# Attention stage regrouped into nine one-bank score tiles, with four score slots, three probability buffers and a new schedule for bias chunks and outputs

A Trainium2 kernel in raw Bass, reviewed for correctness before it was run.

## The reference

~~~python
import numpy as np
import jax
import jax.numpy as jnp
def _softmax(x, axis=-1):
    return jax.nn.softmax(x, axis=axis)
def _gelu(x):
    return jax.nn.gelu(x, approximate=True)
def _silu(x):
    return jax.nn.silu(x)
def _sigmoid(x):
    return jax.nn.sigmoid(x)
def _layernorm(x, axis=-1, eps=1e-05):
    m = jnp.mean(x, axis=axis, keepdims=True)
    v = jnp.var(x, axis=axis, keepdims=True)
    return (x - m) / jnp.sqrt(v + eps)
def _scatter_add(tgt, idx, src, axis=0):
    return tgt.at[idx].add(src)
def _segment_sum(src, seg, n):
    return jax.ops.segment_sum(src, seg, n)
kernel_name = 'mk_sandwich_d1_jaxref_r8_26acef'
def setup_inputs(seed: int=0):
    np.random.seed(seed)
    _w = jnp.asarray
    def _L0_attn_setup():
        import jax, jax.numpy as jnp
        import numpy as np
        B, S, E, H, P = (2, 256, 128, 16, 256)
        HD = E // H
        key = jax.random.key(seed)
        ks = jax.random.split(key, 10)
        std = E ** (-0.5)
        x = jax.random.normal(ks[0], (B, S, E), jnp.float32)
        Wq = jax.random.normal(ks[1], (E, E), jnp.float32) * std
        Wk = jax.random.normal(ks[2], (E, E), jnp.float32) * std
        Wv = jax.random.normal(ks[3], (E, E), jnp.float32) * std
        Wo = jax.random.normal(ks[4], (E, E), jnp.float32) * std
        rel_key = jax.random.normal(ks[5], (P, HD), jnp.float32) * 0.02
        z = jnp.zeros((E,), jnp.float32)
        return {'x': x, 'Wq': Wq, 'bq': z, 'Wk': Wk, 'bk': z, 'Wv': Wv, 'bv': z, 'Wo': Wo, 'bo': z, 'rel_key': rel_key}
    _L0_attn_in = _L0_attn_setup()
    def _L0_ffn_setup():
        import jax, jax.numpy as jnp
        import numpy as np
        D_IN, D_HID = (128, 512)
        def _ternary(key, shape):
            return jax.random.randint(key, shape, -1, 2).astype(jnp.float32)
        def _tlin(x, w, s):
            return jnp.einsum('bsi,oi->bso', x, w) * s
        key = jax.random.key(seed)
        ks = jax.random.split(key, 12)
        inv = lambda fan: 1.0 / np.sqrt(fan).astype(np.float32)
        return {'x': jax.random.normal(ks[0], (4, 256, D_IN), dtype=jnp.float32), 'w1_w': _ternary(ks[1], (D_HID, D_IN)), 'w1_s': jax.random.uniform(ks[2], (D_HID,), dtype=jnp.float32) * inv(D_IN), 'w2_w': _ternary(ks[3], (D_HID, D_IN)), 'w2_s': jax.random.uniform(ks[4], (D_HID,), dtype=jnp.float32) * inv(D_IN), 'h1_w': _ternary(ks[5], (D_HID, D_HID)), 'h1_s': jax.random.uniform(ks[6], (D_HID,), dtype=jnp.float32) * inv(D_HID), 'h2_w': _ternary(ks[7], (D_HID, D_HID)), 'h2_s': jax.random.uniform(ks[8], (D_HID,), dtype=jnp.float32) * inv(D_HID), 'w3_w': _ternary(ks[9], (D_IN, D_HID)), 'w3_s': jax.random.uniform(ks[10], (D_IN,), dtype=jnp.float32) * inv(D_HID)}
    _L0_ffn_in = _L0_ffn_setup()
    _d = {'L0_attn_x': _L0_attn_in['x'], 'L0_attn_Wq': _L0_attn_in['Wq'], 'L0_attn_bq': _L0_attn_in['bq'], 'L0_attn_Wk': _L0_attn_in['Wk'], 'L0_attn_bk': _L0_attn_in['bk'], 'L0_attn_Wv': _L0_attn_in['Wv'], 'L0_attn_bv': _L0_attn_in['bv'], 'L0_attn_Wo': _L0_attn_in['Wo'], 'L0_attn_bo': _L0_attn_in['bo'], 'L0_attn_rel_key': _L0_attn_in['rel_key'], 'L0_ffn_w1_w': _L0_ffn_in['w1_w'], 'L0_ffn_w1_s': _L0_ffn_in['w1_s'], 'L0_ffn_w2_w': _L0_ffn_in['w2_w'], 'L0_ffn_w2_s': _L0_ffn_in['w2_s'], 'L0_ffn_h1_w': _L0_ffn_in['h1_w'], 'L0_ffn_h1_s': _L0_ffn_in['h1_s'], 'L0_ffn_h2_w': _L0_ffn_in['h2_w'], 'L0_ffn_h2_s': _L0_ffn_in['h2_s'], 'L0_ffn_w3_w': _L0_ffn_in['w3_w'], 'L0_ffn_w3_s': _L0_ffn_in['w3_s']}
    _x0 = _d['L0_attn_x']
    _d['L0_attn_x'] = jax.random.normal(jax.random.fold_in(jax.random.key(seed), 1), (4, 1024, 128), dtype=_x0.dtype)
    del _x0
    return _d
def reference(L0_attn_x, L0_attn_Wq, L0_attn_bq, L0_attn_Wk, L0_attn_bk, L0_attn_Wv, L0_attn_bv, L0_attn_Wo, L0_attn_bo, L0_attn_rel_key, L0_ffn_w1_w, L0_ffn_w1_s, L0_ffn_w2_w, L0_ffn_w2_s, L0_ffn_h1_w, L0_ffn_h1_s, L0_ffn_h2_w, L0_ffn_h2_s, L0_ffn_w3_w, L0_ffn_w3_s):
    def _L0_attn_ref(x, Wq, bq, Wk, bk, Wv, bv, Wo, bo, rel_key):
        import jax, jax.numpy as jnp
        import numpy as np
        B, S, E, H, P = (2, 256, 128, 16, 256)
        HD = E // H
        b, s, e = x.shape
        p, hd = rel_key.shape
        h = e // hd
        scale = hd ** (-0.5)
        def split_heads(t):
            return t.reshape(b, s, h, hd).transpose(0, 2, 1, 3)
        q = split_heads(x @ Wq + bq)
        k = split_heads(x @ Wk + bk)
        v = split_heads(x @ Wv + bv)
        scores = jnp.einsum('bhid,bhjd->bhij', q, k)
        rel = jnp.einsum('bhid,pd->bhip', q, rel_key)
        i = jnp.arange(s)[:, None]
        j = jnp.arange(s)[None, :]
        rel_idx = jnp.clip(j - i + p - 1, 0, p - 1)
        bias = jnp.take_along_axis(rel, jnp.broadcast_to(rel_idx[None, None], (b, h, s, s)), axis=3)
        causal = j <= i
        logits = jnp.where(causal[None, None], (scores + bias) * scale, -jnp.inf)
        attn = jax.nn.softmax(logits, axis=-1)
        out = jnp.einsum('bhij,bhjd->bhid', attn, v)
        out = out.transpose(0, 2, 1, 3).reshape(b, s, e)
        return out @ Wo + bo
    def _L0_ffn_ref(x, w1_w, w1_s, w2_w, w2_s, h1_w, h1_s, h2_w, h2_s, w3_w, w3_s):
        import jax, jax.numpy as jnp
        import numpy as np
        D_IN, D_HID = (128, 512)
        def _ternary(key, shape):
            return jax.random.randint(key, shape, -1, 2).astype(jnp.float32)
        def _tlin(x, w, s):
            return jnp.einsum('bsi,oi->bso', x, w) * s
        h = jax.nn.silu(_tlin(x, w1_w, w1_s)) * _tlin(x, w2_w, w2_s)
        h = jax.nn.gelu(_tlin(h, h1_w, h1_s), approximate=False)
        h = jax.nn.gelu(_tlin(h, h2_w, h2_s), approximate=False)
        return _tlin(h, w3_w, w3_s)
    x = L0_attn_x
    x = x + _layernorm(_L0_attn_ref(_layernorm(x, axis=-1), L0_attn_Wq, L0_attn_bq, L0_attn_Wk, L0_attn_bk, L0_attn_Wv, L0_attn_bv, L0_attn_Wo, L0_attn_bo, L0_attn_rel_key), axis=-1)
    x = x + _layernorm(_L0_ffn_ref(_layernorm(x, axis=-1), L0_ffn_w1_w, L0_ffn_w1_s, L0_ffn_w2_w, L0_ffn_w2_s, L0_ffn_h1_w, L0_ffn_h1_s, L0_ffn_h2_w, L0_ffn_h2_s, L0_ffn_w3_w, L0_ffn_w3_s), axis=-1)
    return x
_drawn_inputs = setup_inputs
def setup_inputs(seed=0):
    import zlib
    import numpy as np
    out = dict(_drawn_inputs(seed))
    spreads = {'L0_attn_bq': (0.0, 0.1),
     'L0_attn_bk': (0.0, 0.8),
     'L0_attn_bv': (0.0, 0.1),
     'L0_attn_bo': (0.0, 0.1)}
    factors = {'L0_attn_rel_key': 7.261}
    for name, (base, spread) in spreads.items():
        noise = np.random.default_rng([zlib.crc32(name.encode()), seed]).standard_normal(out[name].shape)
        drawn = base * np.exp(spread * noise) if base else spread * noise
        out[name] = jnp.asarray(drawn.astype(out[name].dtype))
    for name, factor in factors.items():
        out[name] = (out[name] * factor).astype(out[name].dtype)
    return out
~~~

## The kernel before

This version passed the check below.

Parts that the change does not touch are left out, as marked.

~~~python
import concourse.bass as bass
from concourse import mybir
from contextlib import ExitStack
F32 = mybir.dt.float32
F32R = mybir.dt.float32r
BF16 = mybir.dt.bfloat16
ALU = mybir.AluOpType
ACT = mybir.ActivationFunctionType
AX = mybir.AxisListType
B, S, E = 4, 1024, 128
HD, H = 8, 16
P = 256
HID = 512
TOK = B * S
BLK = 128
NB = S // BLK
HG = 4
UNITS = B * H // HG
PARTS = 3
ROWS = PARTS * PARTS * HD
KROWS = 96
EPS = 1e-5
SCALE = float(HD) ** -0.5
MASKED = -1.0e30
GROUPS = [(0,), (1, 7), (2, 6), (3, 5), (4,)]
NG = len(GROUPS)
STEPS = NG * HG
RCH = 16
CHUNKS = 2 * BLK // RCH
HALF = CHUNKS // 2
QB = HG * NB
BG = H // HG
UNIT_QK = PARTS * HD * HG * S
KINDS = 3
BIASCOLS = QB * KINDS * BLK
FC = 512
NC = S // FC
NT = FC // 128
NZ = 4
HC = HID // 128
def is_first(u):
    return isinstance(u, int) and u == 0
def ap(handle, offset, dims):
    return bass.AP(handle, offset, dims)
def wait_alone(eng, sem, value, passed):
    eng.wait_ge(sem, value)
    eng.sem_inc(passed, 1)
def turns(eng, n, body):
    body(0, True)
    with eng.Fori(1, n) as i:
        body(i, False)
# ... lines 52 to 55 left out
def build(nc, ctx, x, Wq, bq, Wk, bk, Wv, bv, Wo, bo, rel, w1, s1, w2, s2, h1, sh1, h2, sh2, w3, s3, out):
    def sb(name, shape, dt=F32, where=ctx):
        return where.enter_context(nc.sbuf_tensor(name, shape, dt))
    def ps(name, shape, where=ctx):
        return where.enter_context(nc.psum_tensor(name, shape, F32))
    def sem(name):
        return ctx.enter_context(nc.semaphore(name))
    q_dram = nc.dram_tensor("q_dram", [UNITS, PARTS, HD, HG, S], BF16, kind="Internal")
    k_dram = nc.dram_tensor("k_dram", [UNITS, HD, PARTS, HG, S], BF16, kind="Internal")
    m_dram = nc.dram_tensor("m_dram", [UNITS, PARTS, HG, S], BF16, kind="Internal")
    v_dram = nc.dram_tensor("v_dram", [B, BG, 128, NB, HG, 32], F32, kind="Internal")
    g_dram = nc.dram_tensor("g_dram", [HD, PARTS, P], BF16, kind="Internal")
    gx_dram = nc.dram_tensor("gx_dram", [HD, 2], F32, kind="Internal")
    ident = sb("ident", [128, 128])
    rel_w = sb("rel_w", [KROWS, P + BLK], BF16)
    o_all = sb("o_all", [128, UNITS * NB * 32])
    one = ExitStack()
    wq_sb, wk_sb, wv_sb = (sb(n, [128, 128], F32, one) for n in ("wq_sb", "wk_sb", "wv_sb"))
# ... lines 74 to 96 left out
    pone = ExitStack()
    p_tr, p_q, p_k, p_v = (ps(n, [128, S], pone) for n in ("p_tr", "p_q", "p_k", "p_v"))
    s_alone = sem("s_alone")
    s_par = sem("s_par")
# ... lines 101 to 118 left out
    LNS = 5
    PRT = 14
    with nc.Block() as block:
        @block.sync
        def _(sp):
            for dst, src in ((wq_sb[:, :], Wq), (wk_sb[:, :], Wk), (wv_sb[:, :], Wv),
# ... lines 125 to 128 left out
                             (rel_t[:, :], ap(rel.tensor, 0, [[1, HD], [HD, P]]))):
                sp.dma_start(dst, src).then_inc(s_par, 16)
            sp.dma_start(xin[:, :, :], ap(x.tensor, 0, [[E, 128], [128 * E, NB], [1, E]])).then_inc(s_xin, 16)
            sp.wait_ge(s_gs, 8)
            sp.dma_start(g_dram.ap(), rel_p[:, :, :]).then_inc(s_gst, 16)
# ... lines 134 to 138 left out
            sp.dma_start(rel_w[0:ROWS, P:P + BLK],
                         ap(g_dram, 0, [[0, PARTS], [P, HD * PARTS], [1, BLK]])).then_inc(s_rw, 16)
            sp.wait_ge(s_rw, 32)
            def batch(b, first):
                sp.wait_ge(s_xh, b + 1)
                nxt = (b + 1) % B
                sp.dma_start(xin[:, :, :], ap(x.tensor, nxt * (S * E), [[E, 128], [128 * E, NB], [1, E]])).then_inc(s_xin, 16)
                sp.wait_ge(s_vst, b + 1)
                for g in range(BG):
# ... lines 148 to 185 left out
        def _(dve):
            dve.wait_ge(s_par, 8 * 16)
            nc.vector.tensor_tensor(kb_c[:, :], bk_c[:, :], r0_c[:, :], ALU.add).then_inc(s_gs, 1)
            nc.vector.tensor_scalar(rel_s[:, :], rel_t[:, :], rel_t[:, 0:1], None, ALU.subtract).then_inc(s_gs, 1)
            dve.wait_ge(s_gs, 2)
            nc.vector.tensor_reduce(out=gx[:, 0:1], in_=rel_s[:, :], op=ALU.max, axis=AX.X).then_inc(s_gs, 1)
            nc.vector.tensor_reduce(out=gx[:, 1:2], in_=rel_s[:, :], op=ALU.min, axis=AX.X).then_inc(s_gs, 1)
            nc.vector.tensor_copy(rel_p[:, 0, :], rel_s[:, :]).then_inc(s_gs, 1)
            dve.wait_ge(s_gs, 5)
# ... lines 195 to 201 left out
            def batch(b, first):
# ... lines 203 to 214 left out
                ln_wait(2)
                nc.vector.tensor_scalar(var_e[:, :], mv[:, :, 1], EPS, None, ALU.add).then_inc(s_ln, 1)
                dve.wait_ge(s_std, b + 1)
                nc.vector.reciprocal(rstd[:, :], std[:, :]).then_inc(s_ln, 1)
                ln_wait(4)
                nc.vector.scalar_tensor_tensor(out=nmr[:, :], in0=mv[:, :, 0], scalar=-1.0, in1=rstd[:, :],
                                               op0=ALU.mult, op1=ALU.mult).then_inc(s_ln, 1)
                ln_wait(5)
                if not first:
# ... lines 224 to 229 left out
                nc.vector.tensor_reduce(out=k_ext[:, 0:1], in_=kf[:, :], op=ALU.max, axis=AX.X).then_inc(s_part, 1)
                nc.vector.tensor_reduce(out=k_ext[:, 1:2], in_=kf[:, :], op=ALU.min, axis=AX.X).then_inc(s_part, 1)
                dve.wait_ge(s_qf, b + 1)
                nc.vector.tensor_scalar(q_pos[:, :], qf[:, :], 0.0, None, ALU.max).then_inc(s_part, 1)
                nc.vector.tensor_scalar(q_neg[:, :], qf[:, :], 0.0, None, ALU.min).then_inc(s_part, 1)
                part_wait(2)
                nc.vector.tensor_tensor(k_ext[:, :], k_ext[:, :], g_ext[:, :], ALU.add).then_inc(s_part, 1)
                part_wait(5)
                for e in range(2):
# ... lines 239 to 243 left out
                nc.vector.tensor_tensor(v_st[:, :, :, 0:HD], p_v[:, :].rearrange("p (n h d) -> p n h d", n=NB, h=H),
                                        bv_b[:, :, :].rearrange("p n (h d) -> p n h d", h=H), ALU.add).then_inc(s_vst, 1)
                dve.wait_ge(s_hi, b * 6 + 2)
                nc.vector.tensor_tensor(q_rest[:, :], qf[:, :], q_parts[:, 0, :], ALU.subtract).then_inc(s_part, 1)
# ... lines 248 to 265 left out
        def _(act):
            act.wait_ge(s_gs, 1)
            act.wait_ge(s_par, 8 * 16)
            def batch(b, first):
# ... lines 270 to 278 left out
                if not first:
                    act.wait_ge(s_part, b * PRT)
                nc.scalar.activation(qf[:, :], p_q[:, :], ACT.Identity, bias=bq_c[:, 0:1]).then_inc(s_qf, 1)
                act.wait_ge(s_k, b + 1)
                nc.scalar.activation(kf[:, :], p_k[:, :], ACT.Identity, bias=kb_c[:, 0:1]).then_inc(s_kf, 1)
                if not first:
                    act.wait_ge(s_qst, b * (16 * PARTS * BG))
# ... lines 286 to 295 left out
                for j in range(2):
                    act.wait_ge(s_u, b * 2 + j + 1)
                    last = nc.scalar.activation(m_neg[:, j * 512:(j + 1) * 512], p_tr[0:H, j * 512:(j + 1) * 512],
                                                ACT.Identity, scale=-1.0)
                    last.then_inc(s_hi, 1)
            turns(act, B, batch)
        @block.tensor
        def _(pe):
            pe.wait_ge(s_par, 8 * 16)
            pe.wait_ge(s_pool, 8)
            def batch(b, first):
# ... lines 307 to 309 left out
                for t in range(NB):
                    last = nc.tensor.transpose(p_tr[:, t * 128:(t + 1) * 128], xh[:, t, :], ident[:, :])
                    if t % 4 == 3:
                        last.then_inc(s_tr, 1)
# ... lines 314 to 316 left out
                for j in range(2):
                    last = nc.tensor.matmul(p_q[:, j * 512:(j + 1) * 512], wq_sb[:, :], xT[:, j * 512:(j + 1) * 512],
                                            start=True, stop=True)
                last.then_inc(s_q, 1)
                if not first:
                    pe.wait_ge(s_kf, b)
                for j in range(2):
                    last = nc.tensor.matmul(p_k[:, j * 512:(j + 1) * 512], wk_sb[:, :], xT[:, j * 512:(j + 1) * 512],
                                            start=True, stop=True)
                last.then_inc(s_k, 1)
                if not first:
                    pe.wait_ge(s_vst, b)
                for t in range(NB):
                    last = nc.tensor.matmul(p_v[:, t * 128:(t + 1) * 128], xT[:, t * 128:(t + 1) * 128], wv_sb[:, :],
                                            start=True, stop=True)
                last.then_inc(s_v, 1)
                pe.wait_ge(s_part, b * PRT + 6)
                for j in range(2):
                    c = slice(j * 512, (j + 1) * 512)
                    nc.tensor.matmul(p_tr[0:H, c], k_sel[:, 0, :], q_pos[:, c], start=True, stop=False)
                    nc.tensor.matmul(p_tr[0:H, c], k_sel[:, 1, :], q_neg[:, c], start=False, stop=True).then_inc(s_u, 1)
            turns(pe, B, batch)
    pone.close()
    one.close()
    two = ExitStack()
    q_sb = [sb(f"q_sb{p}", [KROWS, HG * S], BF16, two) for p in range(2)]
    k_sb = [sb(f"k_sb{p}", [KROWS, HG * S], BF16, two) for p in range(2)]
    v_sb = [sb(f"v_sb{p}", [128, NB, HG * 32], F32, two) for p in range(2)]
    bias = [sb(f"bias{p}", [128, BIASCOLS + 512], F32, two) for p in range(2)]
    probs = [sb(f"probs{p}", [128, HG, 1024], F32, two) for p in range(2)]
    o_raw = sb("o_raw", [128, S], F32, two)
    o_rcp = sb("o_rcp", [128, QB], F32, two)
    ptwo = ExitStack()
    p_s = [ps(f"p_s{p}", [128, 1024], ptwo) for p in range(2)]
    p_o = ps("p_o", [128, S], ptwo)
    p_b = [ps(f"p_b{p}", [128, 512], ptwo) for p in range(2)]
    t_alone = sem("t_alone")
    t_ones = sem("t_ones")
    t_q = [sem(f"t_q{p}") for p in range(2)]
    t_k = [sem(f"t_k{p}") for p in range(2)]
    t_v = [sem(f"t_v{p}") for p in range(2)]
    t_s = sem("t_s")
    t_add = sem("t_add")
    t_exp = sem("t_exp")
    t_pv = sem("t_pv")
    t_bmm = sem("t_bmm")
    t_bev = sem("t_bev")
    t_beva = sem("t_beva")
    t_far = sem("t_far")
    t_near = sem("t_near")
    t_oraw = sem("t_oraw")
    t_otr = sem("t_otr")
    t_rcp = sem("t_rcp")
    t_o = sem("t_o")
    ACT_CH = set(range(HALF, HALF + 4))
    NDVE = CHUNKS - len(ACT_CH)
    def dve_count(c):
        return sum(1 for k in range(c + 1) if k not in ACT_CH)
    def act_count(c):
        return sum(1 for k in range(c + 1) if k in ACT_CH)
    def tile_cols(g):
        col, got = 0, []
        for j in GROUPS[g]:
            got.append((j, col, NB - j))
            col += (NB - j) * BLK
        return got
    def pv_pieces(g):
        got = []
        for j, col, _ in tile_cols(g):
            i = j * BLK
            while i < S:
                end = min(S, (i // 512 + 1) * 512)
                got.append((j, col + i - j * BLK, i, end))
                i = end
        return got
    def bias_q(buf, kind, c):
        r = (c % HALF) * RCH
        return bias[buf][:, 0:BIASCOLS].rearrange("p (q k r) -> p k q r", k=KINDS, r=BLK)[:, kind, :, r:r + RCH]
    with nc.Block() as block:
        @block.sync
        def _(sp):
            def load_qk(u, p):
                sp.dma_start(q_sb[p][0:ROWS, :], ap(q_dram, u * UNIT_QK,
                             [[HG * S, PARTS * HD], [0, PARTS], [1, HG * S]])).then_inc(t_q[p], 16)
                sp.dma_start(q_sb[p][ROWS:ROWS + PARTS, :], ap(m_dram, u * (HG * PARTS * S),
                             [[HG * S, PARTS], [1, HG * S]])).then_inc(t_q[p], 16)
                sp.dma_start(k_sb[p][0:ROWS, :], ap(k_dram, u * UNIT_QK,
                             [[0, PARTS], [HG * S, PARTS * HD], [1, HG * S]])).then_inc(t_k[p], 16)
            def load_v(u, p):
                sp.dma_start(v_sb[p][:, :, :], ap(v_dram, u * (128 * NB * HG * 32),
                             [[NB * HG * 32, 128], [HG * 32, NB], [1, HG * 32]])).then_inc(t_v[p], 16)
            sp.wait_ge(t_ones, 4)
            for p in range(2):
                load_qk(p, p)
                load_v(p, p)
            with sp.Fori(0, UNITS // 2 - 1) as i:
                for p in range(2):
                    sp.wait_ge(t_s, i * (2 * STEPS) + (p + 1) * STEPS)
                    load_qk(i * 2 + p + 2, p)
                    sp.wait_ge(t_pv, i * (2 * NG) + (p + 1) * NG)
                    load_v(i * 2 + p + 2, p)
        @block.gpsimd
        def _(pool):
            for p in range(2):
                nc.gpsimd.memset(q_sb[p][64:KROWS, :], 0.0).then_inc(t_ones, 1)
                pool.wait_ge(t_ones, 2 * p + 1)
                nc.gpsimd.memset(k_sb[p][64:KROWS, :], 1.0).then_inc(t_ones, 1)
                pool.wait_ge(t_ones, 2 * p + 2)
            def masks(n, buf, c):
                r = c * RCH
                wait_alone(pool, t_bev, n[0], t_alone)
                nc.gpsimd.affine_select(out=bias_q(buf, 2, c), in_=bias_q(buf, 0, c), compare_op=ALU.is_ge, fill=0.0,
                                        base=-1 - r, pattern=[[0, QB], [-1, RCH]], channel_multiplier=1).then_inc(t_far, 1)
                wait_alone(pool, t_far, n[1], t_alone)
                nc.gpsimd.affine_select(out=bias_q(buf, 0, c), in_=bias_q(buf, 0, c), compare_op=ALU.is_ge, fill=MASKED,
                                        base=r, pattern=[[0, QB], [1, RCH]], channel_multiplier=-1).then_inc(t_near, 1)
            for c in range(HALF):
                masks((dve_count(c), c + 1), 0, c)
            with pool.Fori(0, UNITS // 2 - 1) as i:
                for p in range(2):
                    for c in range(HALF):
                        masks((i * (2 * NDVE) + (p + 1) * NDVE + dve_count(c), i * (2 * HALF) + (p + 1) * HALF + c + 1),
                              1 - p, c)
            for c in range(HALF):
                masks(((UNITS - 1) * NDVE + dve_count(c), (UNITS - 1) * HALF + c + 1), 1, c)
        @block.tensor
        def _(pe):
            def scores(T, p, s, first=False):
                g, h = divmod(s, HG)
                if not first:
                    pe.wait_ge(t_exp, T - 1)
                tile = p_s[s % 2]
                for j, col, n in tile_cols(g):
                    i, c = j * BLK, col
                    while i < S:
                        w = min(S - i, 512 - c % 512)
                        last = nc.tensor.matmul(tile[:, c:c + w], k_sb[p][:, h * S + j * BLK:h * S + (j + 1) * BLK],
                                                q_sb[p][:, h * S + i:h * S + i + w], start=True, stop=True)
                        i, c = i + w, c + w
                last.then_inc(t_s, 1)
            def relative(before, p, c, first=False):
                if not first:
                    pe.wait_ge(t_bev, before[0])
                    pe.wait_ge(t_beva, before[1])
                q = q_sb[p][:, :].rearrange("k (q r) -> k r q", r=BLK)
                bank = p_b[c % 2]
                for k in range(RCH):
                    r = (c % HALF) * RCH + k
                    w0 = P - 1 - r if c < HALF else BLK - 1 - r
                    last = nc.tensor.matmul(bank[:, k * QB:(k + 1) * QB], rel_w[:, w0:w0 + BLK], q[:, r, :],
                                            start=True, stop=True)
                last.then_inc(t_bmm, 1)
            def copies(u_dve, u_act, c):
                if c >= 2:
                    return u_dve + dve_count(c - 2), u_act + act_count(c - 2)
                k = CHUNKS - 2 + c
                return u_dve - NDVE + dve_count(k), u_act - len(ACT_CH) + act_count(k)
            def values(need_exp, p, g, piece):
                pieces = pv_pieces(g)
                if piece >= len(pieces):
                    return
                if piece == 0:
                    pe.wait_ge(t_exp, need_exp)
                j, c, i, end = pieces[piece]
                for h in range(HG):
                    last = nc.tensor.matmul(p_o[32 * h:32 * h + 32, i:end], v_sb[p][:, j, h * 32:(h + 1) * 32],
                                            probs[(p + g) % 2][:, h, c:c + end - i],
                                            start=(j == 0), stop=(j == (3 if end <= 512 else 4)))
                if piece == len(pieces) - 1:
                    last.then_inc(t_pv, 1)
            def unit(u, p, last_unit):
                T0 = u * STEPS
                for s in range(HG, STEPS):
                    g, h = divmod(s, HG)
                    scores(T0 + s, p, s)
                    if g == 1 and h == 1:
                        pe.wait_ge(t_v[p], loads(u, p))
                        if not is_first(u):
                            pe.wait_ge(t_o, u)
                    if h >= 1:
                        values(T0 + g * HG, p, g - 1, h - 1)
                    if not last_unit:
                        c = s - HG
                        if c == 0:
                            pe.wait_ge(t_q[1 - p], 2 * loads_next(u, p))
                        relative(copies((u + 1) * NDVE, (u + 1) * len(ACT_CH), c), 1 - p, c)
                if last_unit:
                    values(T0 + STEPS, p, NG - 1, 0)
                else:
                    pe.wait_ge(t_k[1 - p], loads_next(u, p))
                    for s in range(HG):
                        scores(T0 + STEPS + s, 1 - p, s)
                        if s == 1:
                            values(T0 + STEPS, p, NG - 1, 0)
                pe.wait_ge(t_oraw, u + 1)
                for n in range(NB):
                    last = nc.tensor.transpose(p_o[:, n * BLK:(n + 1) * BLK], o_raw[:, n * BLK:(n + 1) * BLK], ident[:, :])
                last.then_inc(t_otr, 1)
            turn = [None]
            def loads(u, p):
                return turn[0] * 16 + 16
            def loads_next(u, p):
                return turn[0] * 16 + 16 + 16 * p
            pe.wait_ge(t_q[0], 32)
            for c in range(CHUNKS):
                relative(copies(0, 0, c) if c >= 2 else None, 0, c, first=c < 2)
            pe.wait_ge(t_k[0], 16)
            for s in range(HG):
                scores(s, 0, s, first=s < 2)
            turn[0] = 0
            unit(0, 0, False)
            unit(1, 1, False)
            with pe.Fori(1, UNITS // 2 - 1) as i:
                turn[0] = i
                for p in range(2):
                    unit(i * 2 + p, p, False)
            turn[0] = UNITS // 2 - 1
            unit(UNITS - 2, 0, False)
            unit(UNITS - 1, 1, True)
        @block.vector
        def _(dve):
            def add(T, p, s):
                g, h = divmod(s, HG)
                dve.wait_ge(t_s, T + 1)
                for j, col, n in tile_cols(g):
                    nb = min(KINDS, n)
                    start = h * (NB * KINDS * BLK) + j * (KINDS * BLK)
                    term = bias[p][:, start:start + nb * 512].rearrange("p (k x) -> p k x", x=512)[:, :, 0:BLK]
                    cols = p_s[s % 2][:, col:col + nb * BLK].rearrange("p (k x) -> p k x", x=BLK)
                    last = nc.vector.tensor_tensor(cols, cols, term, ALU.add)
                last.then_inc(t_add, 1)
            def copy_bank(n, buf, c):
                dve.wait_ge(t_bmm, n)
                nc.vector.tensor_copy(bias_q(buf, 0 if c < HALF else 1, c),
                                      p_b[c % 2][:, :].rearrange("p (r q) -> p q r", q=QB)).then_inc(t_bev, 1)
            def ready(u):
                dve.wait_ge(t_near, u * HALF + HALF)
                dve.wait_ge(t_bev, u * NDVE + NDVE)
                dve.wait_ge(t_beva, u * len(ACT_CH) + len(ACT_CH))
            def unit(u, p, last_unit):
                for s in range(HG, STEPS):
                    add(u * STEPS + s, p, s)
                    c = s - HG
                    if not last_unit and c not in ACT_CH:
                        copy_bank((u + 1) * CHUNKS + c + 1, 1 - p, c)
                if not last_unit:
                    ready(u + 1)
                    for s in range(HG):
                        add((u + 1) * STEPS + s, 1 - p, s)
                dve.wait_ge(t_otr, u + 1)
                o_t = p_o[:, :].rearrange("p (q d) -> p q d", d=32)
                nc.vector.reciprocal(o_rcp[:, :], o_t[:, :, HD]).then_inc(t_rcp, 1)
                dve.wait_ge(t_rcp, u + 1)
                dst = o_all[:, bass.ds(u * (QB * HD), QB * HD)]
                nc.vector.tensor_tensor(dst.rearrange("p (q d) -> p q d", d=HD), o_t[:, :, 0:HD],
                                        o_rcp[:, :].unsqueeze(2).broadcast_to([128, QB, HD]), ALU.mult).then_inc(t_o, 1)
            for c in range(CHUNKS):
                if c not in ACT_CH:
                    copy_bank(c + 1, 0, c)
            ready(0)
            for s in range(HG):
                add(s, 0, s)
            unit(0, 0, False)
            unit(1, 1, False)
            with dve.Fori(1, UNITS // 2 - 1) as i:
                for p in range(2):
                    unit(i * 2 + p, p, False)
            unit(UNITS - 2, 0, False)
            unit(UNITS - 1, 1, True)
        @block.scalar
        def _(act):
            def exps(u, p, s):
                g, h = divmod(s, HG)
                act.wait_ge(t_add, u * STEPS + s + 1)
                width = sum(n for _, _, n in tile_cols(g)) * BLK
                nc.scalar.activation(probs[(p + g) % 2][:, h, 0:width], p_s[s % 2][:, 0:width], ACT.Exp,
                                     scale=SCALE).then_inc(t_exp, 1)
            def copy_bank(n, buf, c):
                act.wait_ge(t_bmm, n)
                nc.scalar.activation(bias_q(buf, 1, c), p_b[c % 2][:, :].rearrange("p (r q) -> p q r", q=QB),
                                     ACT.Copy).then_inc(t_beva, 1)
            def unit(u, p, last_unit):
                for s in range(HG, STEPS):
                    g, h = divmod(s, HG)
                    if h == 0 and not (is_first(u) and g == 1):
                        act.wait_ge(t_pv, u * NG + g - 1)
                    exps(u, p, s)
                    c = s - HG
                    if not last_unit and c in ACT_CH:
                        copy_bank((u + 1) * CHUNKS + c + 1, 1 - p, c)
                if not last_unit:
                    act.wait_ge(t_pv, u * NG + NG - 1)
                    exps(u + 1, 1 - p, 0)
                    exps(u + 1, 1 - p, 1)
                act.wait_ge(t_pv, u * NG + NG)
                if not is_first(u):
                    act.wait_ge(t_otr, u)
                nc.scalar.activation(o_raw[:, :], p_o[:, :], ACT.Copy).then_inc(t_oraw, 1)
                if not last_unit:
                    exps(u + 1, 1 - p, 2)
                    exps(u + 1, 1 - p, 3)
            for c in sorted(ACT_CH):
                copy_bank(c + 1, 0, c)
            for s in range(HG):
                exps(0, 0, s)
            unit(0, 0, False)
            unit(1, 1, False)
            with act.Fori(1, UNITS // 2 - 1) as i:
                for p in range(2):
                    unit(i * 2 + p, p, False)
            unit(UNITS - 2, 0, False)
            unit(UNITS - 1, 1, True)
    ptwo.close()
    two.close()
    stage3(nc, ctx, sb, ps, sem, ident, o_all, x, Wo, bo, w1, s1, w2, s2, h1, sh1, h2, sh2, w3, s3, out)
def stage3(nc, ctx, sb, ps, sem, ident, o_all, x, Wo, bo, w1, s1, w2, s2, h1, sh1, h2, sh2, w3, s3, out):
    wo_sb = sb("wo_sb", [128, 128])
    bo_b = sb("bo_b", [128, NC * NT, 128])
    s1_c, s2_c, sh1_c, sh2_c = (sb(n, [128, HC]) for n in ("s1_c", "s2_c", "sh1_c", "sh2_c"))
    s3_c = sb("s3_c", [128, 1])
    WEIGHTS = [("w1", w1, HC, E), ("w2", w2, HC, E), ("h1", h1, HC, HID), ("h2", h2, HC, HID), ("w3", w3, 1, HID)]
    whi = [sb(f"{n}_hi", [128, cols // 128, rows * 128], F32R) for n, _, rows, cols in WEIGHTS]
    wlo = [sb(f"{n}_lo", [128, cols // 128, rows * 128], F32R) for n, _, rows, cols in WEIGHTS]
    x1_all = sb("x1_all", [128, TOK])
    x1T_hi = sb("x1T_hi", [128, S], F32R)
# ... lines 642 to 650 left out
    mv3, mv4 = (sb(n, [128, NB, 2]) for n in ("mv3", "mv4"))
    low_max = sb("low_max", [128, len(WEIGHTS)])
    low_any = sb("low_any", [128, 1])
    low_flag = sb("low_flag", [1, 1], mybir.dt.int32)
    ve3, sd3, rs3, nm3, ve4, sd4, rs4 = (sb(n, [128, NB]) for n in ("ve3", "sd3", "rs3", "nm3", "ve4", "sd4", "rs4"))
    nat = ExitStack()
    wnat = [sb(f"{n}_nat", [128, rows, cols], F32, nat) for n, _, rows, cols in WEIGHTS]
    nat.close()
    hid_hi = [[sb(f"hid{k}_{l}_hi", [128, HC, FC], F32R) for l in range(2)] for k in range(NC)]
    hid_lo = [[sb(f"hid{k}_{l}_lo", [128, HC, FC], F32R) for l in range(2)] for k in range(NC)]
    p_z = [ps(f"p_z{k}", [128, FC]) for k in range(NZ)]
    p_pre = [ps(f"p_pre{k}", [128, FC]) for k in range(NC)]
    p_post = [ps(f"p_post{k}", [128, FC]) for k in range(NC)]
    a_alone = sem("a_alone")
    a_small = sem("a_small")
    a_wl = [sem(f"a_wl{n}") for n in range(len(WEIGHTS))]
    a_w = sem("a_w")
    a_whi, a_wlo = sem("a_whi"), sem("a_wlo")
# ... lines 669 to 683 left out
    PRE, POST = 15, 6
    ACTS = 3 * HC * NC
    GHI = 2 * HC * NC
    ZT = NC * (2 * HC + 2 * HC + 1)
    TILES = [(0, k, w, o) for k in range(NC) for o in range(HC) for w in range(2)]
    TILES += [(l, k, l + 1, o) for l in (1, 2) for k in range(NC) for o in range(HC)]
    TILES += [(3, k, 4, 0) for k in range(NC)]
    assert len(TILES) == ZT
    def split_of(l, k, o):
        return (l * NC + k) * HC + o
    def reader(idx):
        l, k, w, o = TILES[idx]
        if l == 3:
            return w_zT, NC, k
        if l == 0 and w == 1:
            return f_mul, NC * HC, k * HC + o
        if l == 0:
            return f_act, ACTS, split_of(l, k, o)
        return f_ghi, GHI, split_of(l, k, o) - NC * HC
    wbanks = [(w, k, rows) for w, (_, _, rows, cols) in enumerate(WEIGHTS) for k in range(cols // 128)]
    with nc.Block() as block:
        @block.sync
        def _(sp):
# ... lines 707 to 710 left out
            for dst, src in [(wo_sb[:, :], Wo), (bo_b[:, :, :], ap(bo.tensor, 0, [[0, 128], [0, NB], [1, 128]])),
                             (s3_c[:, :], s3.rearrange("(p a) -> p a", a=1))] + \
                    [(d[:, :], ap(v.tensor, 0, [[1, 128], [128, HC]]))
                     for d, v in ((s1_c, s1), (s2_c, s2), (sh1_c, sh1), (sh2_c, sh2))]:
                sp.dma_start(dst, src).then_inc(a_small, 16)
            def tokens(n):
                sp.dma_start(xres[:, :, :], ap(x.tensor, n * (S * E), [[E, 128], [128 * E, NB], [1, E]])).then_inc(r_x, 16)
            def store(n):
                sp.wait_ge(w_dv, n * POST + POST)
# ... lines 720 to 744 left out
        def _(pe):
            def weight_bank(i):
# ... lines 747 to 755 left out
                last.then_inc(a_w, 1)
            def transposes(dst, src, t0):
                for t in range(NT):
                    last = nc.tensor.transpose(dst[:, t * 128:(t + 1) * 128], src(t0 + t), ident[:, :])
# ... lines 760 to 815 left out
            for i in range(2, len(wbanks)):
                weight_bank(i)
            pe.wait_ge(a_wlo, len(wbanks))
            pre_hidden(0)
            def turn(n, first, last, low_parts):
# ... lines 821 to 843 left out
            pe.wait_ge(a_low, 3)
            nc.tensor.matmul(p_post[0][0:1, 0:128], low_any[:, :], ident[:, :], start=True, stop=True).then_inc(a_sum, 1)
            pe.wait_ge(a_low, 4)
            low = pe.value_load(low_flag[0:1, 0:1], min_val=0, max_val=1)
# ... lines 848 to 853 left out
        def _(act):
# ... lines 855 to 873 left out
            def activations(n, l, k, first):
# ... lines 875 to 877 left out
                for idx, (tl, tk, w, o) in enumerate(TILES):
                    if (tl, tk) == (l, k) and not (l == 0 and w == 1):
                        act.wait_ge(f_z, n * ZT + idx + 1)
                        nc.scalar.activation(act_f[k][:, o, :], p_z[idx % NZ][:, :], fn,
                                             scale=sc[:, o:o + 1]).then_inc(f_act, 1)
                        if l > 0:
                            nc.scalar.activation(hid_hi[k][l % 2][:, o, :], p_z[idx % NZ][:, :], fn,
                                                 scale=sc[:, o:o + 1]).then_inc(f_ghi, 1)
            def outputs(n, first):
                if not first:
                    act.wait_ge(w_tr, n * NC)
                for k in range(NC):
                    idx = ZT - NC + k
                    act.wait_ge(f_z, n * ZT + idx + 1)
                    nc.scalar.activation(zT[:, k * FC:(k + 1) * FC], p_z[idx % NZ][:, :], ACT.Copy,
                                         scale=s3_c[:, 0:1]).then_inc(w_zT, 1)
            def post_root(n):
                act.wait_ge(w_dv, n * POST + 3)
# ... lines 896 to 931 left out
        def _(dve):
# ... lines 933 to 937 left out
            def statistics(st, mv, ve, src, chain, base, k):
# ... lines 939 to 945 left out
                dve.wait_ge(chain, base + k + 1)
                nc.vector.tensor_scalar(ve[:, :], mv[:, :, 1], EPS, None, ALU.add).then_inc(chain, 1)
            def pre_step(ins, n, k):
                ins.then_inc(r_dv, 1)
# ... lines 950 to 956 left out
            def pre_y(n, first):
                if not first:
                    dve.wait_ge(r_xtr, n * NC)
                for k in range(NC):
                    dve.wait_ge(r_y, n * NC + k + 1)
                    nc.vector.tensor_tensor(y[:, k * NT:(k + 1) * NT, :], p_pre[k][:, :].rearrange("p (t e) -> p t e", e=E),
                                            bo_b[:, k * NT:(k + 1) * NT, :], ALU.add).then_inc(r_dv, 1)
                dve.wait_ge(r_dv, n * PRE + 2)
                statistics(st3, mv3, ve3, lambda t: y[:, t, :], r_dv, n * PRE, 3)
# ... lines 966 to 993 left out
            def post_out(n, first):
                dve.wait_ge(w_sd, n + 1)
                nc.vector.reciprocal(rs4[:, :], sd4[:, :]).then_inc(w_dv, 1)
                dve.wait_ge(w_dv, n * POST + 4)
                if not first:
# ... lines 999 to 1003 left out
                dve.wait_ge(w_dv, n * POST + 5)
                nc.vector.tensor_tensor(res[:, :, :], res[:, :, :], x1_rows(n), ALU.add).then_inc(w_dv, 1)
            def split(n, l, k, o):
                src, place = act_f[k][:, o, :], split_of(l, k, o)
# ... lines 1008 to 1014 left out
            def gated(n, k):
                for o in range(HC):
# ... lines 1017 to 1019 left out
                    nc.vector.scalar_tensor_tensor(out=act_f[k][:, o, :], in0=p_z[idx % NZ][:, :],
                                                   scalar=s2_c[:, o:o + 1], in1=act_f[k][:, o, :],
                                                   op0=ALU.mult, op1=ALU.mult).then_inc(f_mul, 1)
                    dve.wait_ge(f_mul, n * (NC * HC) + k * HC + o + 1)
                    split(n, 0, k, o)
# ... lines 1025 to 1038 left out
            pre_lo(0)
            dve.wait_ge(a_wlo, len(wbanks))
            for w in range(len(WEIGHTS)):
                last = nc.vector.tensor_reduce(out=low_max[:, w:w + 1], in_=wlo[w][:, :, :].bitcast(F32), op=ALU.max,
                                               axis=AX.XY, apply_absolute_value=True)
            last.then_inc(a_low, 1)
            dve.wait_ge(a_low, 1)
            nc.vector.tensor_scalar(low_max[:, :], low_max[:, :], 0.0, None, ALU.is_gt).then_inc(a_low, 1)
            dve.wait_ge(a_low, 2)
            nc.vector.tensor_reduce(out=low_any[:, :], in_=low_max[:, :], op=ALU.max, axis=AX.X).then_inc(a_low, 1)
# ... lines 1049 to 1076 left out
_INS = ['L0_attn_x', 'L0_attn_Wq', 'L0_attn_bq', 'L0_attn_Wk', 'L0_attn_bk', 'L0_attn_Wv', 'L0_attn_bv', 'L0_attn_Wo',
        'L0_attn_bo', 'L0_attn_rel_key', 'L0_ffn_w1_w', 'L0_ffn_w1_s', 'L0_ffn_w2_w', 'L0_ffn_w2_s', 'L0_ffn_h1_w',
        'L0_ffn_h1_s', 'L0_ffn_h2_w', 'L0_ffn_h2_s', 'L0_ffn_w3_w', 'L0_ffn_w3_s']
def kernel(**inputs):
# ... lines 1081 to 1086 left out
    for name in _INS:
        a = _np.ascontiguousarray(inputs[name])
        arrays[f"in_{name}_dram"] = a
        args.append(nc.dram_tensor(f"in_{name}_dram", a.shape, _mybir.dt.from_np(a.dtype), kind="ExternalInput").ap())
    args.append(nc.dram_tensor("out_dram", (B, S, E), _mybir.dt.float32, kind="ExternalOutput").ap())
# ... lines 1092 to 1095 left out
~~~

## The change

The attention stage is recut so that every score tile is exactly 512 columns, one PSUM bank. Four tiles can then be in flight instead of two double-bank ones, and three probability buffers replace the two wide ones. Tiles with no relative-bias term skip the vector add and go straight to the exponential. The sixteen bias chunks are spread over chosen steps, with every fourth one evacuated by the scalar engine, and each unit's output transpose and normalisation move into the next unit's first step.

~~~diff
--- before.py
+++ after.py
@@ -21,9 +21,14 @@
 KROWS = 96
 EPS = 1e-5
 SCALE = float(HD) ** -0.5
 MASKED = -1.0e30
-GROUPS = [(0,), (1, 7), (2, 6), (3, 5), (4,)]
+GROUPS = [[(0, 0, 4)], [(0, 4, 4)], [(1, 1, 3), (7, 7, 1)], [(1, 4, 4)], [(2, 2, 2), (6, 6, 2)], [(2, 4, 4)],
+          [(5, 5, 3), (3, 3, 1)], [(3, 4, 4)], [(4, 4, 4)]]
+FINAL = [(3, 3, 1), (4, 4, 4)]
+TCOLS = 4 * BLK
+SLOTS = 4
+PBUFS = 3
 NG = len(GROUPS)
 STEPS = NG * HG
 RCH = 16
 CHUNKS = 2 * BLK // RCH
@@ -341,14 +346,14 @@
     two = ExitStack()
     q_sb = [sb(f"q_sb{p}", [KROWS, HG * S], BF16, two) for p in range(2)]
     k_sb = [sb(f"k_sb{p}", [KROWS, HG * S], BF16, two) for p in range(2)]
     v_sb = [sb(f"v_sb{p}", [128, NB, HG * 32], F32, two) for p in range(2)]
-    bias = [sb(f"bias{p}", [128, BIASCOLS + 512], F32, two) for p in range(2)]
-    probs = [sb(f"probs{p}", [128, HG, 1024], F32, two) for p in range(2)]
+    bias = [sb(f"bias{p}", [128, BIASCOLS + 1024], F32, two) for p in range(2)]
+    probs = [sb(f"probs{p}", [128, HG, TCOLS], F32, two) for p in range(PBUFS)]
     o_raw = sb("o_raw", [128, S], F32, two)
     o_rcp = sb("o_rcp", [128, QB], F32, two)
     ptwo = ExitStack()
-    p_s = [ps(f"p_s{p}", [128, 1024], ptwo) for p in range(2)]
+    p_s = [ps(f"p_s{p}", [128, TCOLS], ptwo) for p in range(SLOTS)]
     p_o = ps("p_o", [128, S], ptwo)
     p_b = [ps(f"p_b{p}", [128, 512], ptwo) for p in range(2)]
     t_alone = sem("t_alone")
     t_ones = sem("t_ones")
@@ -367,29 +372,28 @@
     t_oraw = sem("t_oraw")
     t_otr = sem("t_otr")
     t_rcp = sem("t_rcp")
     t_o = sem("t_o")
-    ACT_CH = set(range(HALF, HALF + 4))
+    ACT_CH = {3, 7, 11, 15}
+    OUT_AT = 0
+    EXP_FIRST = 3
+    ADDS = sum(HG for g in range(NG) if any(i - j < KINDS for j, i, _ in GROUPS[g]))
+    CH_STEP = [8, 10, 12, 13, 14, 15, 18, 20, 21, 22, 23, 26, 28, 29, 30, 31]
     NDVE = CHUNKS - len(ACT_CH)
     def dve_count(c):
         return sum(1 for k in range(c + 1) if k not in ACT_CH)
     def act_count(c):
         return sum(1 for k in range(c + 1) if k in ACT_CH)
-    def tile_cols(g):
-        col, got = 0, []
-        for j in GROUPS[g]:
-            got.append((j, col, NB - j))
-            col += (NB - j) * BLK
+    def chunk_at(s):
+        return CH_STEP.index(s) if s in CH_STEP else None
+    def pieces(g):
+        got, col = [], 0
+        for j, i, n in GROUPS[g]:
+            got.append((j, i, n, col))
+            col += n * BLK
         return got
-    def pv_pieces(g):
-        got = []
-        for j, col, _ in tile_cols(g):
-            i = j * BLK
-            while i < S:
-                end = min(S, (i // 512 + 1) * 512)
-                got.append((j, col + i - j * BLK, i, end))
-                i = end
-        return got
+    def term_pieces(g):
+        return [(j, i - j, min(KINDS - (i - j), n), col) for j, i, n, col in pieces(g) if i - j < KINDS]
     def bias_q(buf, kind, c):
         r = (c % HALF) * RCH
         return bias[buf][:, 0:BIASCOLS].rearrange("p (q k r) -> p k q r", k=KINDS, r=BLK)[:, kind, :, r:r + RCH]
     with nc.Block() as block:
@@ -443,17 +447,13 @@
         def _(pe):
             def scores(T, p, s, first=False):
                 g, h = divmod(s, HG)
                 if not first:
-                    pe.wait_ge(t_exp, T - 1)
-                tile = p_s[s % 2]
-                for j, col, n in tile_cols(g):
-                    i, c = j * BLK, col
-                    while i < S:
-                        w = min(S - i, 512 - c % 512)
-                        last = nc.tensor.matmul(tile[:, c:c + w], k_sb[p][:, h * S + j * BLK:h * S + (j + 1) * BLK],
-                                                q_sb[p][:, h * S + i:h * S + i + w], start=True, stop=True)
-                        i, c = i + w, c + w
+                    pe.wait_ge(t_exp, T - SLOTS + 1)
+                for j, i, n, c in pieces(g):
+                    last = nc.tensor.matmul(p_s[s % SLOTS][:, c:c + n * BLK],
+                                            k_sb[p][:, h * S + j * BLK:h * S + (j + 1) * BLK],
+                                            q_sb[p][:, h * S + i * BLK:h * S + (i + n) * BLK], start=True, stop=True)
                 last.then_inc(t_s, 1)
             def relative(before, p, c, first=False):
                 if not first:
                     pe.wait_ge(t_bev, before[0])
@@ -471,33 +471,41 @@
                     return u_dve + dve_count(c - 2), u_act + act_count(c - 2)
                 k = CHUNKS - 2 + c
                 return u_dve - NDVE + dve_count(k), u_act - len(ACT_CH) + act_count(k)
             def values(need_exp, p, g, piece):
-                pieces = pv_pieces(g)
-                if piece >= len(pieces):
+                got = pieces(g)
+                if piece >= len(got):
                     return
                 if piece == 0:
                     pe.wait_ge(t_exp, need_exp)
-                j, c, i, end = pieces[piece]
+                j, i, n, c = got[piece]
                 for h in range(HG):
-                    last = nc.tensor.matmul(p_o[32 * h:32 * h + 32, i:end], v_sb[p][:, j, h * 32:(h + 1) * 32],
-                                            probs[(p + g) % 2][:, h, c:c + end - i],
-                                            start=(j == 0), stop=(j == (3 if end <= 512 else 4)))
-                if piece == len(pieces) - 1:
+                    last = nc.tensor.matmul(p_o[32 * h:32 * h + 32, i * BLK:(i + n) * BLK],
+                                            v_sb[p][:, j, h * 32:(h + 1) * 32],
+                                            probs[g % PBUFS][:, h, c:c + n * BLK],
+                                            start=(j == 0), stop=((j, i, n) in FINAL))
+                if piece == len(got) - 1:
                     last.then_inc(t_pv, 1)
+            def outputs(done):
+                pe.wait_ge(t_oraw, done)
+                for n in range(NB):
+                    last = nc.tensor.transpose(p_o[:, n * BLK:(n + 1) * BLK], o_raw[:, n * BLK:(n + 1) * BLK], ident[:, :])
+                last.then_inc(t_otr, 1)
             def unit(u, p, last_unit):
                 T0 = u * STEPS
                 for s in range(HG, STEPS):
                     g, h = divmod(s, HG)
                     scores(T0 + s, p, s)
-                    if g == 1 and h == 1:
+                    if s == HG + OUT_AT and not is_first(u):
+                        outputs(u)
+                    if g == 1 and h == 2:
                         pe.wait_ge(t_v[p], loads(u, p))
                         if not is_first(u):
                             pe.wait_ge(t_o, u)
-                    if h >= 1:
-                        values(T0 + g * HG, p, g - 1, h - 1)
-                    if not last_unit:
-                        c = s - HG
+                    if h >= 2:
+                        values(T0 + g * HG, p, g - 1, h - 2)
+                    c = chunk_at(s)
+                    if not last_unit and c is not None:
                         if c == 0:
                             pe.wait_ge(t_q[1 - p], 2 * loads_next(u, p))
                         relative(copies((u + 1) * NDVE, (u + 1) * len(ACT_CH), c), 1 - p, c)
                 if last_unit:
@@ -507,12 +515,8 @@
                     for s in range(HG):
                         scores(T0 + STEPS + s, 1 - p, s)
                         if s == 1:
                             values(T0 + STEPS, p, NG - 1, 0)
-                pe.wait_ge(t_oraw, u + 1)
-                for n in range(NB):
-                    last = nc.tensor.transpose(p_o[:, n * BLK:(n + 1) * BLK], o_raw[:, n * BLK:(n + 1) * BLK], ident[:, :])
-                last.then_inc(t_otr, 1)
             turn = [None]
             def loads(u, p):
                 return turn[0] * 16 + 16
             def loads_next(u, p):
@@ -521,9 +525,9 @@
             for c in range(CHUNKS):
                 relative(copies(0, 0, c) if c >= 2 else None, 0, c, first=c < 2)
             pe.wait_ge(t_k[0], 16)
             for s in range(HG):
-                scores(s, 0, s, first=s < 2)
+                scores(s, 0, s, first=s < SLOTS)
             turn[0] = 0
             unit(0, 0, False)
             unit(1, 1, False)
             with pe.Fori(1, UNITS // 2 - 1) as i:
@@ -532,19 +536,30 @@
                     unit(i * 2 + p, p, False)
             turn[0] = UNITS // 2 - 1
             unit(UNITS - 2, 0, False)
             unit(UNITS - 1, 1, True)
+            outputs(UNITS)
         @block.vector
         def _(dve):
             def add(T, p, s):
                 g, h = divmod(s, HG)
+                terms = term_pieces(g)
+                if not terms:
+                    return
                 dve.wait_ge(t_s, T + 1)
-                for j, col, n in tile_cols(g):
-                    nb = min(KINDS, n)
-                    start = h * (NB * KINDS * BLK) + j * (KINDS * BLK)
-                    term = bias[p][:, start:start + nb * 512].rearrange("p (k x) -> p k x", x=512)[:, :, 0:BLK]
-                    cols = p_s[s % 2][:, col:col + nb * BLK].rearrange("p (k x) -> p k x", x=BLK)
+                j, k, n, col = terms[0]
+                start = h * (NB * KINDS * BLK) + j * (KINDS * BLK) + k * TCOLS
+                if len(terms) == 2 and terms[1][2] == n:
+                    term = bias[p][:, start:start + 4 * KINDS * BLK * 2].rearrange(
+                        "p (t k x) -> p t k x", t=2, x=TCOLS)[:, :, 0:n, 0:BLK]
+                    cols = p_s[s % SLOTS][:, :].rearrange("p (t k x) -> p t k x", t=2, x=BLK)
                     last = nc.vector.tensor_tensor(cols, cols, term, ALU.add)
+                else:
+                    for j, k, n, col in terms:
+                        start = h * (NB * KINDS * BLK) + j * (KINDS * BLK) + k * TCOLS
+                        term = bias[p][:, start:start + n * TCOLS].rearrange("p (k x) -> p k x", x=TCOLS)[:, :, 0:BLK]
+                        cols = p_s[s % SLOTS][:, col:col + n * BLK].rearrange("p (k x) -> p k x", x=BLK)
+                        last = nc.vector.tensor_tensor(cols, cols, term, ALU.add)
                 last.then_inc(t_add, 1)
             def copy_bank(n, buf, c):
                 dve.wait_ge(t_bmm, n)
                 nc.vector.tensor_copy(bias_q(buf, 0 if c < HALF else 1, c),
@@ -552,25 +567,28 @@
             def ready(u):
                 dve.wait_ge(t_near, u * HALF + HALF)
                 dve.wait_ge(t_bev, u * NDVE + NDVE)
                 dve.wait_ge(t_beva, u * len(ACT_CH) + len(ACT_CH))
+            def outputs(done):
+                dve.wait_ge(t_otr, done)
+                o_t = p_o[:, :].rearrange("p (q d) -> p q d", d=32)
+                nc.vector.reciprocal(o_rcp[:, :], o_t[:, :, HD]).then_inc(t_rcp, 1)
+                dve.wait_ge(t_rcp, done)
+                dst = o_all[:, bass.ds((done - 1) * (QB * HD), QB * HD)]
+                nc.vector.tensor_tensor(dst.rearrange("p (q d) -> p q d", d=HD), o_t[:, :, 0:HD],
+                                        o_rcp[:, :].unsqueeze(2).broadcast_to([128, QB, HD]), ALU.mult).then_inc(t_o, 1)
             def unit(u, p, last_unit):
                 for s in range(HG, STEPS):
                     add(u * STEPS + s, p, s)
-                    c = s - HG
-                    if not last_unit and c not in ACT_CH:
+                    if s == HG + OUT_AT and not is_first(u):
+                        outputs(u)
+                    c = chunk_at(s)
+                    if not last_unit and c is not None and c not in ACT_CH:
                         copy_bank((u + 1) * CHUNKS + c + 1, 1 - p, c)
                 if not last_unit:
                     ready(u + 1)
                     for s in range(HG):
                         add((u + 1) * STEPS + s, 1 - p, s)
-                dve.wait_ge(t_otr, u + 1)
-                o_t = p_o[:, :].rearrange("p (q d) -> p q d", d=32)
-                nc.vector.reciprocal(o_rcp[:, :], o_t[:, :, HD]).then_inc(t_rcp, 1)
-                dve.wait_ge(t_rcp, u + 1)
-                dst = o_all[:, bass.ds(u * (QB * HD), QB * HD)]
-                nc.vector.tensor_tensor(dst.rearrange("p (q d) -> p q d", d=HD), o_t[:, :, 0:HD],
-                                        o_rcp[:, :].unsqueeze(2).broadcast_to([128, QB, HD]), ALU.mult).then_inc(t_o, 1)
             for c in range(CHUNKS):
                 if c not in ACT_CH:
                     copy_bank(c + 1, 0, c)
             ready(0)
@@ -582,40 +600,42 @@
                 for p in range(2):
                     unit(i * 2 + p, p, False)
             unit(UNITS - 2, 0, False)
             unit(UNITS - 1, 1, True)
+            outputs(UNITS)
         @block.scalar
         def _(act):
             def exps(u, p, s):
                 g, h = divmod(s, HG)
-                act.wait_ge(t_add, u * STEPS + s + 1)
-                width = sum(n for _, _, n in tile_cols(g)) * BLK
-                nc.scalar.activation(probs[(p + g) % 2][:, h, 0:width], p_s[s % 2][:, 0:width], ACT.Exp,
-                                     scale=SCALE).then_inc(t_exp, 1)
+                if term_pieces(g):
+                    act.wait_ge(t_add, u * ADDS + sum(1 for k in range(s + 1) if term_pieces(k // HG)))
+                else:
+                    act.wait_ge(t_s, u * STEPS + s + 1)
+                nc.scalar.activation(probs[g % PBUFS][:, h, :], p_s[s % SLOTS][:, :], ACT.Exp, scale=SCALE).then_inc(t_exp, 1)
             def copy_bank(n, buf, c):
                 act.wait_ge(t_bmm, n)
                 nc.scalar.activation(bias_q(buf, 1, c), p_b[c % 2][:, :].rearrange("p (r q) -> p q r", q=QB),
                                      ACT.Copy).then_inc(t_beva, 1)
             def unit(u, p, last_unit):
                 for s in range(HG, STEPS):
                     g, h = divmod(s, HG)
-                    if h == 0 and not (is_first(u) and g == 1):
-                        act.wait_ge(t_pv, u * NG + g - 1)
+                    if h == 0 and not (is_first(u) and g < PBUFS):
+                        act.wait_ge(t_pv, u * NG + g - PBUFS + 1)
                     exps(u, p, s)
-                    c = s - HG
+                    c = chunk_at(s)
                     if not last_unit and c in ACT_CH:
                         copy_bank((u + 1) * CHUNKS + c + 1, 1 - p, c)
                 if not last_unit:
-                    act.wait_ge(t_pv, u * NG + NG - 1)
-                    exps(u + 1, 1 - p, 0)
-                    exps(u + 1, 1 - p, 1)
+                    act.wait_ge(t_pv, u * NG + NG - PBUFS + 1)
+                    for s in range(EXP_FIRST):
+                        exps(u + 1, 1 - p, s)
                 act.wait_ge(t_pv, u * NG + NG)
                 if not is_first(u):
                     act.wait_ge(t_otr, u)
                 nc.scalar.activation(o_raw[:, :], p_o[:, :], ACT.Copy).then_inc(t_oraw, 1)
                 if not last_unit:
-                    exps(u + 1, 1 - p, 2)
-                    exps(u + 1, 1 - p, 3)
+                    for s in range(EXP_FIRST, HG):
+                        exps(u + 1, 1 - p, s)
             for c in sorted(ACT_CH):
                 copy_bank(c + 1, 0, c)
             for s in range(HG):
                 exps(0, 0, s)
~~~

## The check

The check is the build for the chip, then a run in the instruction-level simulator with its race detector on. The run must end, and the outputs must be finite and agree with the reference within bounds. The ways it can end:

A. it passes
B. a data race: two accesses to the same memory (SBUF, PSUM or DRAM) that nothing orders, a PSUM bank conflict among them
C. a semaphore race: a wait that different increments can meet, or an increment or clear that is not ordered with a wait and can change what the wait sees
D. deadlock or hang: instructions wait on each other for ever, whether the build finds the cycle, the simulator stops, or the run times out
E. NaN or inf turns up in an output or on the way
F. wrong values: finite, but they differ from the reference by more than the check allows
G. a read of memory that was never written or still holds another tile's data, or an access out of bounds
H. the build refuses the kernel: no space, an operand or instruction that the hardware rules do not allow, or a check of the builder such as low-precision accumulation
I. the chip stops the program with an error

## The review, before the run

**Least trusted: `ACT_CH = {3, 7, 11, 15}` against the scalar engine's `copy_bank`.**
- `CHUNKS` is 16 and `HALF` is 8. Chunks 0–7 are the near-diagonal bias (kind 0) and chunks 8–15 are kind 1.
- The vector engine picks the destination with `bias_q(buf, 0 if c < HALF else 1, c)`.
- The scalar engine still writes `bias_q(buf, 1, c)` unconditionally. That was right for the old set, 8–11. It is wrong for chunks 3 and 7.
- Chunk 3 lands in kind 1, columns 48–63 of each block, and chunk 11 later overwrites it there. Chunk 7 lands in columns 112–127 and chunk 15 overwrites it. Kind 1 therefore ends up correct.
- Kind 0, columns 48–63 and 112–127, gets no copy from either engine.

**The consumer of those columns.**
- Pool runs `masks` for every `c in range(HALF)` and reads `in_=bias_q(buf, 0, c)` for kinds 2 and 0.
- Its only producer wait is `wait_alone(pool, t_bev, n[0], t_alone)` with `dve_count(c)`. For c=3 that is 3, already met by chunks 0, 1 and 2. No wait names `t_beva`.
- In the prologue, Pool's fourth mask therefore reads 32 strips of 16 columns in `bias[0]` that stage two never wrote. They hold NaN fill or leftover bytes of the closed `one` tensors.
- `affine_select` passes the data wherever the predicate holds, so the bad values would go on to `add`, Exp and the output.
- An added wait alone would not help, because the destination is wrong too.

**Is it a race first?** The misplaced write and its overwrite are both on the scalar engine. They are ordered through `t_beva`, `relative` and `t_bmm`: chunk 11's matmuls wait for `act_count(9)` = 2. Pool's read has no concurrent writer.

**Checked and found safe.**
- Coverage: the nine groups hold each causal (key, query) block once, four blocks per group.
- PSUM: 4 `p_s` + 2 `p_o` + 2 `p_b` = 8 banks. No score matmul crosses a bank.
- SBUF: `bias` grows by 8 KiB per partition in total and `probs` shrinks by 8 KiB, so the footprint is unchanged.
- Score slots: `pe.wait_ge(t_exp, T - SLOTS + 1)` means exp T−4 is done. 36 % 4 = 0, so slots line up across units.
- Probabilities: 9 % 3 = 0. `u * NG + g - PBUFS + 1` is exactly the completion of group G−3, and the group-0 wait `u * NG + NG - PBUFS + 1` agrees.
- Adds: groups 1 and 3 have no term. `ADDS` = 7·4 = 28 matches the `t_add` increments per unit. Tiles without a term wait on `t_s`.
- Term addressing: the step from kind k to k+1 is 384+128 = 512. In the merged add, j=2 to j=6 is 4·384 = 1536, which the (2, 3, 512) view gives. Its highest end is 9984+3072 = 13056, inside 13312.
- Accumulation: j=0 starts each bank and quadrant once. `FINAL` names the last write to each bank, (3,3,1) and (4,4,4).
- Values: at most two pieces per group, issued at h=2 and h=3 for the first eight groups and, for the last group, at `s == 1` of the next unit's tiles or after the loop in the last unit, so `t_pv` rises nine times a unit.
- Outputs: the `o_raw` copy of unit u−1 raises `t_oraw` to u. PE transposes at step 4, the vector engine reads after `t_otr`, and PE waits `t_o` ≥ u before the first value matmul. The scalar engine waits `t_otr` ≥ u before overwriting `o_raw`. The `done - 1` offsets run from 0 to 15.
- Bias banks: `copies` counts both engines correctly for the new set, including wrap-around. `CH_STEP` has 16 entries, all at most 31, and the `t_q` wait sits at chunk 0.
- Progress: no wait cycle found. Pool's thresholds are all reached, so the bad read does execute.

The remaining doubt is how the read is reported: as unwritten or stale memory, or as the NaN it yields. Finite leftovers could show up as wrong values.

A 2%, B 4%, C 1%, D 2%, E 34%, F 6%, G 49%, H 2%, I 0%.

Forecast: G.

## The result

The version read memory that it had not written, or went out of bounds.

~~~text
RuntimeError: Attempt to read data for sbuf tensor bias0 (id: 53) accessed memory that's potentially conflicting with
  - q_parts (line 63, 
~~~

## The repair

A later version passed the same check. Against the failing version:

~~~diff
--- before.py
+++ after.py
@@ -367,19 +367,19 @@
     t_bmm = sem("t_bmm")
     t_bev = sem("t_bev")
     t_beva = sem("t_beva")
     t_far = sem("t_far")
     t_near = sem("t_near")
     t_oraw = sem("t_oraw")
     t_otr = sem("t_otr")
     t_rcp = sem("t_rcp")
     t_o = sem("t_o")
-    ACT_CH = {3, 7, 11, 15}
+    ACT_CH = {9, 11, 13, 15}
     OUT_AT = 0
     EXP_FIRST = 3
     ADDS = sum(HG for g in range(NG) if any(i - j < KINDS for j, i, _ in GROUPS[g]))
     CH_STEP = [8, 10, 12, 13, 14, 15, 18, 20, 21, 22, 23, 26, 28, 29, 30, 31]
     NDVE = CHUNKS - len(ACT_CH)
     def dve_count(c):
         return sum(1 for k in range(c + 1) if k not in ACT_CH)
     def act_count(c):
         return sum(1 for k in range(c + 1) if k in ACT_CH)
~~~

## Why

**The fault.** The change sets `ACT_CH = {3, 7, 11, 15}`, so the scalar engine now evacuates two chunks of the near half. `CHUNKS` is 16 and `HALF` is 8, so chunks 0–7 belong to kind 0 and chunks 8–15 to kind 1.

The vector engine's `copy_bank` picks the kind: `bias_q(buf, 0 if c < HALF else 1, c)`. The scalar engine's `copy_bank` does not: it always writes `bias_q(buf, 1, c)`. The earlier set, `set(range(HALF, HALF + 4))`, was 8–11, all in the far half, so the constant 1 was correct there and that version passed.

With the new set, chunk 3 goes to kind 1, columns 48–63 of each block, and chunk 7 to kind 1, columns 112–127. Chunks 11 and 15 later overwrite those strips with the right data. Kind 0 receives nothing from either engine in the same columns, because the vector engine skips every chunk in `ACT_CH`.

**How the message arises.** Before the loop, Pool runs `masks` for each `c in range(HALF)` on buffer 0.
- For c = 0, 1 and 2 it waits for `t_bev` at 1, 2 and 3, and reads strips that the vector engine has copied.
- For c = 3, `dve_count(3)` is still 3, so the wait is met by chunks 0, 1 and 2. The first `affine_select` then reads `in_=bias_q(buf, 0, c)`, which no instruction of this stage has written.

Those bytes of `bias0` still belong to tensors allocated earlier, and the tool names `q_parts`. The only other reader of `bias[0]` is the vector engine's `add`. Its first use comes after `ready(0)`, which needs `t_near` at 8, that is, all eight prologue masks. So Pool meets the unwritten strip first.

**The repair.** The one changed line shown is `ACT_CH = {9, 11, 13, 15}`. Every member is at least `HALF`.
- The scalar engine's fixed kind 1 is then right for each of its chunks.
- The vector engine copies all of chunks 0–7 into kind 0.
- For c below 8, `dve_count(c)` becomes c + 1, so Pool's wait on `t_bev` now covers the chunk that it reads.

This is a cure: the missing bytes are written and the wait orders the read after the write. The set still has four members, so `NDVE` stays 12 and the waits built on `NDVE` and `len(ACT_CH)` keep their totals. The nine groups, the four score slots, the three probability buffers and the moved outputs stay as they were, and the later version passed. They had no part in the fault.

**What another cure would need.** Keeping chunks 3 and 7 on the scalar engine would take at least two edits: the destination `0 if c < HALF else 1` in its `copy_bank`, and a Pool wait that covers those copies, for example one on `t_beva` (not run). Correcting the destination alone would leave Pool's read unordered against the scalar engine's write.

**Not settled.** The message is cut off and names no reading instruction; the mask for chunk 3 follows from the code order. Which bytes of `q_parts` lie under the strip is not shown. What the outputs would have been had the read been allowed is not shown either.

## On a chip

It would do harm on a chip too. Kind 0, and kind 2 which Pool derives from it, would take leftover bytes, wherever Pool's selects keep their input, for 32 of every 128 query columns and feed them through `add` into the exponential, giving wrong or non-finite results. This rests on the kernel's code, since no instruction writes the right data there; it was not run on a chip.

## The review in hindsight

The review named the cause and chose the right letter. The deciding step was to set the two `copy_bank` functions side by side under the new set: "The scalar engine still writes `bias_q(buf, 1, c)` unconditionally." It then followed the missing strip to its reader and computed that the wait was already met: "For c=3 that is 3, already met by chunks 0, 1 and 2." It also saw that an added wait alone would not cure a wrong destination. The remaining hesitation between G and E concerned only how the read would be reported.

There is one slip of arithmetic that did not matter. The review says "`bias` grows by 8 KiB per partition in total" and "the footprint is unchanged". Each `bias` buffer gains 512 columns of 4 bytes, 2 KiB, so the two gain 4 KiB. `probs` goes from 32 KiB to 24 KiB. Together they shrink by 4 KiB, so the conclusion about space stands.

## What to carry to other kernels

When a change alters which work items an engine handles, reread each constant in that engine's code that was true only of the old items, such as a fixed destination index. Then find every consumer of the moved items and check that its wait covers the new producer, by that producer's semaphore or through a chain of other waits: a count that skips moved items can be met before they are done. Where a kernel reuses the memory of closed tensors, check that every strip of a new buffer has a writer before its first reader.
